# A change to a kernel

A Trainium2 kernel in Tile. Each change is traced through the code before it is run; then its result is given, and at the end why.

## The inputs

From the reference program:

~~~python
kernel_name = 'mk_gnn_resnorm_d1_gnn_r16_466f2a'
~~~

The reference program's inputs, by name, type and shape:

~~~text
x: float32 [3125, 128]
src: int32 [100000]
dst: int32 [100000]
edge_type_5: int32 [100000]
L0_gnn_W_Q: float32 [5, 8, 128, 16]
L0_gnn_W_K: float32 [5, 8, 128, 16]
L0_gnn_W_V: float32 [5, 8, 128, 16]
L0_gnn_attn_bias: float32 [5, 8]
L0_gnn_out_proj_w: float32 [128, 128]
L0_gnn_out_proj_b: float32 [128]
L0_gnn_ln_gamma: float32 [128]
L0_gnn_ln_beta: float32 [128]
~~~

## The kernel

This version passes the check below. Parts that the changes do not touch are left out, as marked.

~~~python
import math
from contextlib import ExitStack
import concourse.bass as bass
import concourse.tile as tile
from concourse import mybir
from concourse._compat import with_exitstack
from concourse.masks import make_identity
# ... lines 8 to 13 stand in the diff
PSUM = bass.MemoryType.PSUM
DRAM = bass.MemoryType.DRAM
P = 128
N = 3125
NT = 25
NP = NT * P
R = 5
HEADS = 8
HD = 16
H = 128
# ... lines 24 to 29 left out
SW = H + 2 * HEADS
J = 34
# ... lines 32 to 36 left out
GE = 512
T = GE // P
NGR = -(-E // GE)
HG = 99
HR = NGR - HG
G3 = 3
STEPS = [NGR % G3] + [G3] * (NGR // G3)
NST = len(STEPS)
G0 = [sum(STEPS[:k]) for k in range(NST + 1)]
AT = [(k, i) for k in range(NST) for i in range(STEPS[k])]
WN = 25
WR = WN * R
# ... lines 49 to 54 stand in the diff
SEG = 64
WIDE = GE + 2 * SEG
MW = WIDE + 2
MP = -(-MW // 64) * 64
OPEN = 2.0 ** -100
PADS = GE - SEG - (E - (NGR - 1) * GE) + (2 * HG - NGR) * (GE - SEG)
PW = H + HEADS
# ... lines 62 to 72 left out
B0 = [0] + [T * g + 1 for g in G0[1:-1]] + [NT0]
# ... lines 74 to 92 left out
):
# ... lines 94 to 101 left out
    n_bad = nc.values_load(n_bad_i[0:1, 0:1], min_val=0, max_val=1 << 22)
# ... lines 103 to 107 left out
def slack(b):
    n = min(P * b, N)
    e = E * n / N
    return int(5.0 * max(e * (1 - e / E), 0.0) ** 0.5) + 16 if 0 < n < N else 0
def full_at(b):
    last = P * E // N * (b + 1) + slack(b + 1)
    return -(-min(E, last) // GE) - 1 if b < NT - 1 else NGR - 1
def tiles_of(g):
    return -(-min(GE, E - g * GE) // P)
def block_of(g):
    return min(
        b for b in range(NT)
        if b == NT - 1 or P * E // N * (b + 1) - slack(b + 1) >= min(E, (g + 1) * GE)
# ... lines 121 to 123 left out
):
    nc = tc.nc
    def behind(gather, other):
        if other is not None:
            tc.add_manual_dep(
# ... lines 129 to 131 left out
                reason="leave",
# ... lines 133 to 135 left out
    dram = ctx.enter_context(tc.tile_pool(name="dram", bufs=1, space=DRAM))
    kv_d = dram.tile([((NT - 1) * P + 64) * R, KVW], F32, name="kv_d")
    q_d = dram.tile([NP * R * 3, H], BF16, name="q_d")
    key_d = dram.tile([NGR, GE], BF16, name="key_d")
# ... lines 140 to 147 left out
    first15 = keep("first15", [1, NGR * T], I32)
    oT = keep("oT", [P, N + WN])
# ... lines 150 to 164 left out
    load = pre.enter_context(tc.tile_pool(name="load", bufs=1))
    pps = pre.enter_context(tc.tile_pool(name="pps", bufs=1, space=PSUM))
    work = pre.enter_context(tc.tile_pool(name="work", bufs=2))
    zero = load.tile([P, GE], BF16, name="zero")
    nc.vector.memset(zero, 0.0)
    none = pps.tile([P, GE], F32, name="none", tag="pr", bufs=4)
    def busy(n):
        for _ in range(n):
# ... lines 173 to 180 left out
    at, step = T * G0[EARLY0 + 1] * P, T * G3 * P
# ... lines 182 to 187 left out
    def load_x(c0, c1, queue=nc.sync):
# ... lines 189 to 209 left out
    def load_rows(name, a, pad):
        t = load.tile([HG, 2, GE], I32, name=name)
        nc.vector.memset(t[:, 1, :], pad)
        nc.sync.dma_start(t[:, 0, :], a[: HG * GE].rearrange("(g i) -> g i", i=GE))
        nc.sync.dma_start(
            t[: HR - 1, 1, :], a[HG * GE : (NGR - 1) * GE].rearrange("(g i) -> g i", i=GE)
        )
        return t
    def last_row(t, a):
        rest = E - (NGR - 1) * GE
        nc.sync.dma_start(
            t[HR - 1 : HR, 1, :rest], a[(NGR - 1) * GE :].rearrange("(g i) -> g i", g=1)
        )
    mid = SEG + 1
    dst_w = load.tile([HG, 2, mid + GE + SEG], I32, name="dst_w")
    nc.vector.memset(dst_w[:, 1, :], FAR)
    nc.vector.memset(dst_w[:, 0, :mid], -1)
    def rows_of(first, n):
        return bass.AP(
            tensor=dst.tensor, offset=dst.offset + first * GE - mid, ap=[[GE, n], [1, mid + GE + SEG]]
# ... lines 230 to 232 left out
    dst_r = dst_w[:, :, mid : mid + GE]
# ... lines 234 to 238 left out
    nc.sync.dma_start(
        dst_w[0:1, 0, mid:], dst[: GE + SEG].rearrange("(g i) -> g i", g=1)
    )
    rest = E - (NGR - 1) * GE
    nc.sync.dma_start(
        dst_w[HR - 1 : HR, 1, : mid + rest],
        dst[(NGR - 1) * GE - mid :].rearrange("(g i) -> g i", g=1),
# ... lines 246 to 274 left out
    def lowest(i):
        if i == 0:
            nc.vector.memset(lo, 0.0)
        for b in range(i, NT - 1, 4):
            a, e = (full_at(b + j) + 1 if b + j < NT - 1 else NGR for j in range(2))
            if a < e:
                nc.vector.memset(lo[:, a:e], float(P * (b + 1)))
    def highest(i):
        for b in range(i, NT, 4):
            mine = [g for g in range(NGR) if block_of(g) == b]
            if mine:
                nc.vector.memset(hi[:, mine[0] : mine[-1] + 1], float(P * (b + 1) - 1))
    def clear(i):
        n = -(-(N + WN) // 4)
        nc.vector.memset(oT[:, i * n : min((i + 1) * n, N + WN)], 0.0)
# ... lines 290 to 295 left out
    def early_types():
        nc.vector.tensor_scalar(
            nkx, early_turned_up("early_typ", early_typ), -float(P), row_of,
# ... lines 299 to 304 left out
    def early_gather(n, leave=None):
        for _ in range(n):
# ... lines 307 to 309 left out
            behind(
# ... lines 311 to 316 left out
                leave,
            )
    early_gather(LEAD)
    def turn(b):
        tp = pps.tile([P, P], F32, name="tp", tag="tr", bufs=2)
        nc.tensor.transpose(tp, xn[:, b, :], ident)
        xT = work.tile([P, P], F32, name="xT", bufs=6)
        (nc.vector.tensor_copy if b == 0 else nc.scalar.copy)(xT, tp)
        return xT
    kv_to = wkv.rearrange("h r s (k d) -> h s r k d", d=HD)
    q_to = wq.rearrange("h r (k d) -> h r k d", d=HD)
    for n, d0 in enumerate(range(0, HD, 4)):
        if n == 2:
            xT = {b: turn(b) for b in range(2)}
        wp = pps.tile([P, 4, 2, R, HEADS], F32, name="wp", tag="pr", bufs=4)
        for d in range(4):
            nc.tensor.transpose(
                wp[:, d].rearrange("h s r k -> h (s r k)"), wn[:, d0 + d :: HD],
                ident[: 2 * R * HEADS, : 2 * R * HEADS],
            )
        for s in range(2):
            (nc.scalar.copy if n % 2 else nc.vector.tensor_copy)(
                kv_to[:, s, :, :, d0 : d0 + 4], wp[:, :, s].rearrange("h d r k -> h r k d")
            )
    held = {}
# ... lines 342 to 345 left out
    def query_weights(d0):
        wnq = held["wnq"]
        wp = pps.tile([P, 8, R, HEADS], F32, name="wpq", tag="wp", bufs=2)
        for d in range(8):
            nc.tensor.transpose(
                wp[:, d].rearrange("h r k -> h (r k)"), wnq[:, d0 + d :: HD],
                ident[: R * HEADS, : R * HEADS],
            )
        nc.scalar.copy(q_to[:, :, :, d0 : d0 + 8], wp.rearrange("h d r k -> h r k d"))
# ... lines 355 to 358 left out
    def begins():
        ends = load.tile([HG, 2, T + 1], F32, name="ends")
        nc.vector.tensor_copy(ends[:, :, :T], dst_r[:, :, ::P])
        nc.vector.tensor_copy(ends[:, :, T], dst_r[:, :, GE - 1])
        for s in range(2):
            n = HR if s else HG
            rows = pps.tile([P, HG, T], F32, name="rows", tag="wp", bufs=2)[0:1, :n]
            tails = pps.tile([P, HG], F32, name="tails", tag="tr", bufs=2)[0:1, :n]
            for t in range(T):
                nc.tensor.matmul(
                    rows[:, :, t], ends[:, s, t : t + 1], ident[:HG, :n], start=True, stop=True
                )
            nc.tensor.matmul(tails, ends[:, s, T:], ident[:HG, :n], start=True, stop=True)
# ... lines 372 to 378 stand in the diff
            marks.append(nc.vector.tensor_copy(lrf[:, 0, g], tails))
            if s:
                at = NTILE - 1 - HG * T
                nc.vector.tensor_copy(lrf[:, 0, NGR - 1 :], lr)
                nc.vector.tensor_tensor(
                    last, lrf[:, 0, NGR - 1 :],
                    rows.rearrange("o g t -> o (g t)")[:, at : at + 1], op=ALU.subtract,
                )
        nc.vector.memset(first15[:, NTILE:], 0)
# ... lines 388 to 395 left out
    def spills():
        nc.vector.scalar_tensor_tensor(
            gap[:, 1:], gap[:, 1:], float(R), nkey[:, T - 1, : NGR - 1],
# ... lines 399 to 427 left out
    def lanes():
# ... lines 429 to 435 left out
        nc.vector.scalar_tensor_tensor(
            rsum, five, -float(R), rsum, op0=ALU.is_gt, op1=ALU.mult
# ... lines 438 to 442 left out
    def table(b, xT):
# ... lines 444 to 447 left out
        for n, (c0, c1) in enumerate(((0, 4), (4, 8), (8, 10))):
            pr = pps.tile([P, 4, H], F32, name="pr", tag="pr", bufs=4)
            nc.tensor.matmul(
                pr[:, : c1 - c0, :], xT, wf[:, c0:c1, :], start=True, stop=True
# ... lines 452 to 457 left out
            done = (c0, c1) if b == NT - 1 else (0, c1)
            if b == NT - 1 or c1 == 2 * R:
                nc.sync.dma_start(
                    rows[:, done[0] * H : done[1] * H],
                    kvs[:n_, done[0] : done[1]].rearrange("p s h -> p (s h)"),
                )
    kvrow = load.tile([HG, 2, GE], F32, name="kvrow")
    keyr = load.tile([HG, 2, GE], F32, name="keyr")
    near = load.tile([HG, 2, T], F32, name="near")
    typr = load.tile([HG, 2, GE], F32, name="typr")
    def keys_a():
# ... lines 469 to 471 left out
        for s in range(2):
            nc.vector.tensor_scalar(
                keyr[:, s, :], dst_r[:, s, :], basef[:, s : s + 1], float(R),
                op0=ALU.subtract, op1=ALU.mult,
            )
        nc.vector.tensor_copy(near, keyr[:, :, ::P])
# ... lines 478 to 481 left out
    def keys_b():
        nc.vector.tensor_tensor(keyr, keyr, typ_r, op=ALU.add)
        keyb = load.tile([HG, 2, GE], BF16, name="keyb")
        nc.vector.tensor_tensor(
            keyb.rearrange("g s (t i) -> g (s t) i", i=P),
            keyr.rearrange("g s (t i) -> g (s t) i", i=P),
            near.rearrange("g s t -> g (s t)")[:, :, None].to_broadcast([HG, 2 * T, P]),
# ... lines 489 to 491 left out
    def keys_c():
        nc.vector.scalar_tensor_tensor(
            kvrow.rearrange("g s i -> g (s i)"), src_r.rearrange("g s i -> g (s i)"), float(R),
# ... lines 495 to 522 left out
    def put_typ(ep, s, r):
        n = HR if s else HG
        mark = nc.vector.tensor_scalar(
            shut[:, r, s * HG * T : (s * HG + n) * T],
            ep[:, :n].rearrange("p g t -> p (g t)"), float(r), SHUT,
# ... lines 528 to 531 left out
    srt = load.tile([HG, 2, GE], BF16, name="srt")
    def sorted_rows():
        nc.vector.tensor_tensor(
            srt[:, :, : GE - 1], dst_r[:, :, : GE - 1], dst_r[:, :, 1:], op=ALU.is_gt
        )
    def count_rows():
        nc.vector.tensor_reduce(vio[:HG, 0:1], srt[:, :, : GE - 1], AX.XY, ALU.add)
    def short_rows():
        nc.vector.tensor_tensor(
            srt[:, :, : GE - SEG], dst_r[:, :, : GE - SEG], dst_r[:, :, SEG:], op=ALU.is_equal
        )
    def count_short():
        nc.vector.tensor_reduce(vio[:HG, 1:2], srt[:, :, : GE - SEG], AX.XY, ALU.add)
    def wide_ends():
        nc.vector.tensor_tensor(lrf[:, 1, :], lrf[:, 0, :], frf, op=ALU.subtract)
        nc.vector.tensor_scalar(
            lrf[:, 1, :], lrf[:, 1, :], float(WN - 1), None, op0=ALU.is_gt, op1=ALU.add,
# ... lines 549 to 562 left out
    def short_tiles():
# ... lines 564 to 567 left out
        nc.vector.tensor_scalar(
            spans, spans, float(QN - 1), None, op0=ALU.is_gt, op1=ALU.add,
            accum_out=vio[:HG, 6:7],
        )
    def short_end():
        nc.vector.tensor_scalar(
            vio[0:1, 7:8], last, float(QN - 1), None, op0=ALU.is_gt
        )
    def checks():
# ... lines 577 to 579 left out
        nc.vector.tensor_scalar_add(n_bad_i, vio[0:1, 0:1], -float(PADS + 1))
# ... lines 581 to 588 left out
    def late_x():
        load_x(20, NT - 1)
        nc.sync.dma_start(xn[: N - full, NT - 1, :], x[full:])
    side = {
# ... lines 593 to 613 left out
        22: [lambda: spot(0)],
    }
    def store_rows(b, q3):
        nc.sync.dma_start(
            q_d[b * P * R * 3 : (b + 1) * P * R * 3, :].rearrange("(p c) h -> p (c h)", c=3 * R),
            q3.rearrange("p r s h -> p (r s h)"),
        )
    first_q = 4
    live = {}
    def groups(k):
        return range(G0[k], G0[k + 1]) if 0 <= k < NST else ()
    def starts(table, a, b, engine):
        _, at = nc.values_load_multi_w_load_instructions(
# ... lines 627 to 633 stand in the diff
    SPE, ACTE = mybir.EngineType.SP, mybir.EngineType.Activation
    def fetch_keys(k):
        n = B0[k + 1] - B0[k]
        live["kt", k] = kt = ahead.tile([3 * QR, TB * P], BF16, name="kt", bufs=1)
        keys = key_d.rearrange("g e -> (g e)")[B0[k] * P : B0[k + 1] * P]
        nc.sync.dma_start(kt[:, : n * P], keys.partition_broadcast(3 * QR))
    def spot(k):
        n = (B0[k + 1] - B0[k]) * P
        hot = ahead.tile([3 * QR, TB * P], BF16, name="hot", bufs=1)
        kt = live.pop(("kt", k))
        for a in range(0, n, T * P):
            b = min(a + T * P, n)
            if n - b == P:
                b = n
            made = nc.vector.tensor_scalar(
                hot[:, a:b], kt[:, a:b], row_in[: 3 * QR], None, op0=ALU.is_equal
            )
            if b == n:
                break
        live["hot", k] = hot
# ... lines 654 to 663 stand in the diff
        nc.tensor.transpose(tp, xn[:, b, :], ident)
        made["xt", b] = xt = work.tile([P, P], F32, name="xT", bufs=6)
        nc.scalar.copy(xt, tp)
        made["q3", b] = work.tile([P, R, 3, H], BF16, name="q3", tag="kvs", bufs=4)
    def product_q(b, c0, c1):
        n_ = c1 - c0
        pr = pps.tile([P, 4, H], F32, name="pr", tag="pr", bufs=4)
        nc.tensor.matmul(pr[:, :n_], made["xt", b], wq[:, c0:c1, :], start=True, stop=True)
        made["pr", b, c0] = pr[:, :n_]
        nc.scalar.copy(made["q3", b][:, c0:c1, 0, :], pr[:, :n_])
    def parts_q(b, c0, c1):
        pr, q3 = made["pr", b, c0], made["q3", b][:, c0:c1]
# ... lines 676 to 680 left out
    for b in range(NT):
        if b + 2 < NT:
            xT[b + 2] = turn(b + 2)
        table(b, xT.pop(b))
        for f in side.get(b, ()):
# ... lines 686 to 692 left out
    for n, (b, c0, c1) in enumerate(halves):
# ... lines 694 to 696 left out
        for h in halves[max(n - 1, 0) : n] + (halves[-1:] if n == len(halves) - 1 else []):
            parts_q(*h)
            if h[1]:
                store_rows(h[0], made["q3", h[0]])
# ... lines 701 to 713 left out
    ps = ctx.enter_context(tc.tile_pool(name="ps", bufs=1, space=PSUM))
    late = kv_tile("kv_late", KVB - KVA)
    mid = ps.tile([P, 4 * P], F32, name="mid")
    qe = ps.tile([P, T * G3, H], F32, name="qe")
    fin = ps.tile([P, 4 * P], F32, name="fin")
    flow = ctx.enter_context(tc.tile_pool(name="flow", bufs=2))
    def place(k):
        at = k % KVB
        return (early, at * T * G3) if at < KVA else (late, (at - KVA) * T * G3)
    def runs(a, b):
        out_ = []
        for q in range(a, b):
# ... lines 726 to 728 left out
            if out_ and out_[-1][0] is kv and out_[-1][2] == at:
# ... lines 730 to 734 left out
    assert max(early_at) < NST - 1
    tiles = [
# ... lines 737 to 740 left out
        for k in range(NST)
    ]
    issued = []
    def gather(leave=None, n=1):
        for q in sum(tiles, [])[len(issued) :][: max(n, 0)]:
            ((kv, at, _),) = runs(q, q + 1)
            behind(
# ... lines 748 to 753 left out
                leave,
            )
            issued.append(q)
    def point(k, j, leave):
        at = k + (j + 1) / POINTS
        at += KV_LEAD - (KV_LEAD - KV_LOW) * min(max(at / (NST - 3), 0.0), 1.0)
        whole = min(int(at), NST)
        n = sum(len(t) for t in tiles[:whole])
        if whole < NST:
            n += int((at - whole) * len(tiles[whole]) + 1e-6)
        gather(leave, n - len(issued))
    def turn_q(b):
        tp = mid[:, 3 * P :]
        nc.tensor.transpose(tp, xn[:, b, :], ident)
        live["tp", b] = tp
    def turned(b):
        live["xT", b] = xT = flow.tile([P, P], F32, name="xTq", bufs=1)
        nc.scalar.copy(xT, live.pop(("tp", b)))
    def queries(b, c0, c1):
        if c0 == 0:
            live["q3", b] = flow.tile([P, R, 3, H], BF16, name="q3", bufs=2)
        pr = fin[:, : (c1 - c0) * H].rearrange("p (c h) -> p c h", h=H)
        nc.tensor.matmul(pr, live["xT", b], wq[:, c0:c1, :], start=True, stop=True)
        live["pr", b, c0] = pr, live["q3", b][:, c0:c1], c1 - c0
    def first_part(b, c0):
        pr, q3, n = live["pr", b, c0]
        nc.scalar.copy(q3[:, :, 0, :], pr)
    def remainder(b, c0):
        pr, q3, n = live.pop(("pr", b, c0))
        nc.vector.tensor_tensor(pr, pr, q3[:, :, 0, :], op=ALU.subtract)
        live["rem", b, c0] = pr, q3
    def second_part(b, c0):
        rem, q3 = live["rem", b, c0]
        nc.scalar.copy(q3[:, :, 1, :], rem)
# ... lines 788 to 790 left out
    def store_q(b):
        live.pop(("xT", b))
        store_rows(b, live.pop(("q3", b)))
    def fetch_masks(k):
        live["mk", k] = mk = flow.tile([L3, MW], BF16, name="mk", bufs=2)
        for i, g in enumerate(groups(k)):
# ... lines 797 to 799 left out
    def spread_q(k):
        hot, qw = live.pop(("hot", k)), live.pop(("qw", k))
        n = B0[k + 1] - B0[k]
        dest = [qe[:, j, :] for j in range(min(n, T * G3))]
        if k == 0:
            live["qe0"] = qe0 = fin[:, :H]
            dest = [qe0] + dest
        for j in range(n):
            spread = nc.tensor.matmul(
                dest[j], hot[:, j * P : (j + 1) * P], qw[:, j, :], start=True, stop=True
            )
        return spread
    def heads(a):
        return a.rearrange("p g (k d) -> p g k d", d=HD)
    def products(k, c0=0, c1=None):
        a, b = B0[k] + c0, B0[k + 1] if c1 is None else B0[k] + c1
# ... lines 816 to 822 left out
        for kv, c0, c1 in runs(a, b):
            m = n + c1 - c0
            made = nc.vector.tensor_tensor(
# ... lines 826 to 828 left out
        return made
    def piece(k, g):
        n = len(groups(k))
        c0, c1 = T * g, min(T * (g + 1), B0[k + 1] - B0[k])
        a, b = B0[k] + c0, B0[k] + c1
        made = products(k, c0, c1)
        lg = qe[:, c0, : (b - a) * HEADS].rearrange("p (t k) -> p t k", k=HEADS)
        m = 0
        for kv, d0, d1 in runs(a, b):
            summed = nc.vector.tensor_reduce(
                lg[:, m : m + d1 - d0], heads(kv[:, d0:d1, :H]), AX.X, ALU.add
            )
            m += d1 - d0
        into = lanes_of(k).rearrange("p (u j) r k -> p j u r k", u=T)
        closed(into[:, g + 1 : g + 2, : b - a], lg, a)
        if b - a < T:
            nc.vector.memset(lanes_of(k)[:SEG, (T - 1) * (G3 + 1) + n], 0.0)
        return made, summed
    def lanes_of(k):
        if ("lx", k) not in live:
            live["lx", k] = flow.tile([P, T * (G3 + 1), R, HEADS], F32, name="lx", bufs=2)
        return live["lx", k]
# ... lines 851 to 857 stand in the diff
            ),
            shut[:, :, q0 : q0 + n].rearrange("p r n -> p n r")[:, :, :, None].to_broadcast(
                [P, n, R, HEADS]
            ).rearrange("p (g u) r k -> p g u r k", g=m),
            op=ALU.add,
        )
    def logits(k):
        n = len(groups(k))
        lx = lanes_of(k)
        into = lx.rearrange("p (u j) r k -> p j u r k", u=T)
        a, m = max(B0[k], 1), B0[k + 1] - max(B0[k], 1)
        if k == 0:
            l0 = spare[:, T * G3 :]
            ((kv, c0, c1),) = runs(0, 1)
            nc.vector.tensor_reduce(l0, heads(kv[:, c0:c1, :H]), AX.X, ALU.add)
            closed(into[:, 0:1, T - 1 :], l0, 0)
            nc.vector.memset(lx[P - SEG :, (T - 2) * (G3 + 1)], 0.0)
        lg = spare[:, :m]
        n = 0
        for kv, c0, c1 in runs(a, B0[k + 1]):
            made = nc.vector.tensor_reduce(
                lg[:, n : n + c1 - c0], heads(kv[:, c0:c1, :H]), AX.X, ALU.add
            )
            n += c1 - c0
        live["lg", k] = lg
        return made
    def closed_lanes(k):
        n, lg, lx = len(groups(k)), live.pop(("lg", k)), live["lx", k]
# ... lines 886 to 896 stand in the diff
            lanes_of(k + 1)
            new, old = (
                live["lx", j].rearrange("p (u j) r k -> p u j (r k)", u=T)[:, T - 2 :]
                for j in (k + 1, k)
            )
            nc.scalar.copy(new[:, :, 0], old[:, :, n])
        del live["lx", k]
    def turned_lanes(k, c, p, w, t, j):
        n = len(groups(k))
        j += (t + T - 1) % T * (G3 + 1)
        nc.tensor.transpose(
            live["lt", k][: n * LANES, c : c + w],
# ... lines 909 to 911 left out
    def backward_masks(k):
        n = len(groups(k)) * LANES
        at = live["lt", k][:n, SEG + WIDE :]
        nc.scalar.copy(at, live["mk", k][:n, 2:].bitcast(F32))
        live["mb", k] = at.bitcast(BF16)
    def turn_logits(k):
# ... lines 918 to 920 left out
        turned_lanes(k, 2 * SEG + GE, 0, SEG, 0, 1)
    def early_places(k):
        e = early_at[k]
        live["diag"] = at = flow.tile([P, R * P], F32, name="diag", bufs=1)
        nc.scalar.activation(at, wide_at, AF.Abs, bias=nkx[:, e : e + 1], scale=1.0)
        nc.scalar.activation(at, at, AF.Relu, bias=1.0, scale=-1.0)
    def early_turn(k, lt):
        e, at = early_at[k], live.pop("diag")
        for c0, c1 in ((0, GE), (GE, R * P)):
            nc.tensor.matmul(lt[:, c0:c1], xg[:, e, :], at[:, c0:c1], start=True, stop=True)
        live["xr"] = flow.tile([P, R * P], F32, name="xr", bufs=1)
    def early_turned(lt):
        nc.scalar.copy(live["xr"], lt[:, : R * P])
    def early_rows(k):
        xr = live.pop("xr")
        live["rows"] = rows = mid[:, P : 3 * P]
        for r in range(R):
            nc.tensor.matmul(
                rows, xr[:, r * P : (r + 1) * P], wkv[:, r].rearrange("h s c -> h (s c)"),
                start=(r == 0), stop=(r == R - 1),
            )
    def early_keep(k):
        ((kv, c0, _),) = runs(B0[k + 1] - 1, B0[k + 1])
        nc.scalar.copy(kv[:, c0, :], live.pop("rows"))
    def scans(k):
        n = len(groups(k)) * LANES
        mk, lt = live.pop(("mk", k)), live["lt", k][:n, SEG : SEG + WIDE]
        live["run", k] = run = flow.tile([L3, WIDE], F32, name="run", bufs=1)
        there = nc.vector.tensor_tensor_scan(
            run[:n], mk[:n, 1 : WIDE + 1], lt, -BIG, op0=ALU.add, op1=ALU.max
        )
        masks = live.pop(("mb", k), mk[:n, 2:])
        back = nc.vector.tensor_tensor_scan(
            run[:n, SEG:][:, ::-1], masks[:, SEG:][:, ::-1], run[:n, SEG:][:, ::-1],
            -BIG, op0=ALU.add, op1=ALU.max,
        )
        return there, back
    def less_max(k):
# ... lines 959 to 965 stand in the diff
    def exps(k):
        n = len(groups(k)) * LANES
        ls = live["ls", k]
        nc.scalar.activation(ls[:n], ls[:n], AF.Exp, scale=-0.25)
    def turn_exps(k):
        n = len(groups(k))
# ... lines 972 to 980 left out
    def weights(k):
        n = T * len(groups(k))
        live["wv", k] = wv = flow.tile([P, T * G3, PW], F32, name="wv")
        return nc.scalar.copy(wv[:, :n, H:], live["ex", k])
    def weigh(k, g0=0, g1=None):
        a, b = T * g0, T * (len(groups(k)) if g1 is None else g1)
        wv, ex = live["wv", k], live["ex", k]
        kv, at = place(k)
        return nc.vector.tensor_tensor(
            heads(wv[:, a:b, :H]), heads(kv[:, at + a : at + b, H:]),
            ex[:, a:b, :, None].to_broadcast([P, b - a, HEADS, HD]), op=ALU.mult,
        )
    def places(g):
        k, i = AT[g]
        if k == NST - 1:
            at = end_slot()[:, i * T * WR :][:, : T * WR].rearrange("p (t w) -> p t w", t=T)
        else:
            at = flow.tile([P, T, WR], F32, name="at", bufs=5)
# ... lines 999 to 1005 left out
    def sums(g):
        k, i = AT[g]
        pp = live.get(("total", k, i))
        if pp is None:
            pp = total(k)[:, i]
        at, wv = live.pop(("at", g)), live["wv", k]
# ... lines 1012 to 1025 left out
    def both(k):
        if ("both", k) not in live:
            live["both", k] = ps.tile([P, G3 * (PW + HEADS + WN)], F32, name="both")
# ... lines 1029 to 1031 left out
    def norm(k):
        n, pp = len(groups(k)), total(k)
        tot = live["both", k][:, G3 * PW : G3 * (PW + HEADS)].rearrange("p (g c) -> p g c", g=G3)[:WR, :n]
        begun = nc.vector.tensor_scalar_add(tot, pp[:WR, :n, H:PW], 1e-12)
        den = flow.tile([WR, G3, HEADS], F32, name="den", bufs=1)[:, :n]
        nc.vector.reciprocal(den, tot)
        o5 = flow.tile([WR, G3, H], F32, name="o5", bufs=1)
        ended = nc.vector.tensor_tensor(
            o5[:, :n].rearrange("p g (k d) -> p g k d", d=HD),
            pp[:WR, :n, :H].rearrange("p g (k d) -> p g k d", d=HD),
            den[:, :, :, None].to_broadcast([WR, n, HEADS, HD]),
            op=ALU.mult,
        )
        live["o5", k] = o5
        live.pop(("both", k))
        return begun, ended
    def last_norm(pp, tot, i):
        n = pp.shape[1]
        if i == 0:
            live["den"] = flow.tile([WR, G3, HEADS], F32, name="den", bufs=1)
            live["o5", NST - 1] = flow.tile([WR, G3, H], F32, name="o5", bufs=1)
        den, o5 = live["den"][:, i : i + n], live["o5", NST - 1][:, i : i + n]
# ... lines 1054 to 1061 left out
    def last_nodes(room, i, at):
        for j, f in enumerate(at, i):
            nodes = room[:, (j - i) * WN : (j - i + 1) * WN]
            nc.tensor.matmul(nodes, live["o5", NST - 1][:, j], rsum[:WR], start=True, stop=True)
        for j, f in enumerate(at, i):
            nc.scalar.copy(oT[:, bass.ds(f, WN)], room[:, (j - i) * WN : (j - i + 1) * WN])
    def relations(k):
        o5 = live.pop(("o5", k))
        live["nodes", k] = nodes = mid[:, : G3 * WN].rearrange("p (g w) -> p g w", g=G3)
        for i, g in enumerate(groups(k)):
            nc.tensor.matmul(nodes[:, i], o5[:, i], rsum[:WR], start=True, stop=True)
    def by_node(k):
        for i, f in enumerate(starts(first, G0[k], G0[k + 1], ACTE)):
            nc.scalar.copy(oT[:, bass.ds(f, WN)], live["nodes", k][:, i])
    def end_slot():
        kv, at = place(NST - 4)
# ... lines 1078 to 1082 left out
    def lifted(b):
        n = min(P, N - b * P)
# ... lines 1085 to 1087 left out
    def project(b):
        n = min(P, N - b * P)
# ... lines 1090 to 1097 left out
    def pair():
        return flow.tile([P, 2, nc.vector.BN_AGGR_DIM], F32, name="mv", bufs=4)
    def moments(mv, h, n):
        stats = flow.tile([P, nc.vector.BN_STATS_DIM], F32, name="stats")
        nc.vector.bn_stats(stats[:n], h)
        nc.vector.bn_aggr(mv[:n], stats[:n])
    def shifted(b):
        n = min(P, N - b * P)
        if ("mv", b) not in live:
            live["mv", b] = pair()
            nc.vector.memset(live["mv", b], 0.0)
        xb = xn[:, b, :]
        nc.vector.tensor_tensor(xb[:n], xb[:n], beta_t[:n], op=ALU.add)
    def residual(b):
        n = min(P, N - b * P)
        xb = xn[:, b, :]
        if b >= NT - len(ends):
            xb = ends[b - NT + len(ends)]
        h = flow.tile([P, H], F32, name="h", bufs=1)
        nc.vector.tensor_tensor(h[:n], live.pop(("pj", b))[:n], xb[:n], op=ALU.add)
        moments(live["mv", b][:, 0, :], h[:n], n)
        live["h", b] = h
    def roots(b, c0=0, c1=2, last=False):
        sd = flow.tile([P, 2], F32, name="sd")
        if last:
            nc.scalar.activation(
                sd[:, c0:c1], live["mv", b][:, c0:c1, 1], AF.Sqrt, bias=eps_t, scale=1.0
            )
            live["sd", b] = sd, c0, c1, True
            return
        nc.scalar.activation(
            sd[:, c0:c1], live["mv", b][:, c0:c1, 1], AF.Ln, bias=eps_t, scale=1.0
        )
        nc.scalar.activation(sd[:, c0:c1], sd[:, c0:c1], AF.Exp, bias=newton_t, scale=-0.5)
        live["sd", b] = sd, c0, c1, False
    def norms(b):
        sd, c0, c1, last = live.pop(("sd", b))
        mv = live["mv", b]
        near = flow.tile([P, 2], F32, name="near")[:, c0:c1]
        sd_ = sd[:, c0:c1]
        if last:
            nc.vector.reciprocal(sd_, sd_)
        else:
            nc.vector.scalar_tensor_tensor(
                near, mv[:, c0:c1, 1], LN_EPS, sd_, op0=ALU.add, op1=ALU.mult
            )
            nc.vector.scalar_tensor_tensor(near, near, -1.0, sd_, op0=ALU.mult, op1=ALU.mult)
            nc.vector.scalar_tensor_tensor(
                sd_, near, 3.0 * NEWTON**2, sd_, op0=ALU.add, op1=ALU.mult
            )
        if b < NT and c0 == 0:
            n = min(P, N - b * P)
            h = live.pop(("h", b))
            nc.vector.scalar_tensor_tensor(
                h[:n], h[:n], mv[:n, 0, 0:1], gamma_t[:n], op0=ALU.subtract, op1=ALU.mult
            )
            y = flow.tile([P, H], F32, name="y")
            nc.vector.scalar_tensor_tensor(
                y[:n], h[:n], sd[:n, 0:1], xn[:n, b, :], op0=ALU.mult, op1=ALU.add
            )
            if ("mv", b + 1) not in live:
                live["mv", b + 1] = pair()
                nc.vector.memset(live["mv", b + 1], 0.0)
            nxt = live["mv", b + 1]
            moments(nxt[:, 1, :], y[:n], n)
            live["y", b] = y
        if b and c1 == 2:
            n = min(P, N - (b - 1) * P)
            z = flow.tile([P, H], F32, name="z")
            nc.vector.tensor_scalar(
                z[:n], live.pop(("y", b - 1))[:n], mv[:n, 1, 0:1], sd[:n, 1:2],
                op0=ALU.subtract, op1=ALU.mult,
            )
            live["z", b - 1] = z
    def store_z(b):
        n = min(P, N - b * P)
# ... lines 1174 to 1176 left out
        if m < n:
            nc.scalar.dma_start(out[b * P + m : b * P + n, :], z[m:n, :])
    done_at = {b: AT[full_at(b)][0] + 2 for b in range(NT)}
    for b in range(1, NT):
        done_at[b] = max(done_at[b], done_at[b - 1] + 2)
    begun = max(b for b in range(NT) if done_at[b] < NST)
    block_at = {k: b for b, k in done_at.items() if b < begun}
# ... lines 1184 to 1190 stand in the diff
    q_at = {k: b for b, k in q_from.items()}
    gather(n=len(tiles[0]))
    assert len(marks) >= len(tiles[1]) + len(tiles[2])
    for leave in marks[: len(tiles[1]) + len(tiles[2])]:
        gather(leave)
    fetch_rows(0)
    fetch_rows(1)
    fetch_masks(0)
    fetch_masks(1)
    spread_q(0)
    spot(1)
    fetch_keys(2)
    fetch_rows(2)
    def take(k):
        if k + 2 < NST:
            fetch_masks(k + 2)
        if k + 3 < NST:
            fetch_keys(k + 3)
            fetch_rows(k + 3)
    def half(k):
# ... lines 1211 to 1221 stand in the diff
        def sum_next():
# ... lines 1223 to 1308 stand in the diff
            load_lift()
        if rooted:
            store_z(rooted - 1)
    k = NST - 1
    rest = [begun, begun + 1, begun + 2]
    g = list(groups(k))
    assert rest[-1] == NT - 1 and done_at[begun - 1] < k - 1 and done_at[begun] < k
    assert full_at(rest[1]) < G0[k] and len(g) == G3 and len(issued) == NTILE - EARLY
    assert k not in early_at and not {k, k - 1} & set(block_at)
    assert not {k, k - 1, k - 2, k - 3} & set(q_at)
    ahead_g = list(groups(k - 1))
    live["lt", k] = lt = ps.tile([P, T * GE // 2], F32, name="lt")
    for i in range(G3 - 1):
        piece(k, i)
    weigh(k - 1)
    norm(k - 2)
    piece(k, G3 - 1)
    for _ in range(2):
        nc.tensor.matmul(
            lt[:, :GE], ident, wq[:, : GE // H, :], start=True, stop=True
# ... lines 1329 to 1333 left out
    relations(k - 2)
    by_node(k - 2)
    sums(ahead_g[1])
    places(g[0])
    scans(k)
    sums(ahead_g[2])
    for _ in range(2):
# ... lines 1341 to 1343 left out
    less_max(k)
    exps(k)
    shifted(begun)
    residual(begun)
    turn_exps(k)
    weights(k)
# ... lines 1350 to 1352 left out
    live["total", k, G3 - 1] = lt[:, :PW]
    for i in range(G3):
        weigh(k, i, i + 1)
    sums(g[0])
    places(g[2])
    norm(k - 1)
    for b in rest[1:]:
        lifted(b)
        shifted(b)
    roots(begun, last=True)
    sums(g[1])
    relations(k - 1)
    by_node(k - 1)
    norms(begun)
# ... lines 1367 to 1381 left out
    last_norm(lt[:, None, :PW], lt[:WR, None, PW : PW + HEADS], n)
    project(rest[1])
    last_nodes(mid[:, P:], 0, f[:n])
    last_nodes(lt[:, GE:], n, f[n:])
    residual(rest[1])
    roots(rest[1], last=True)
    project(rest[2])
    norms(rest[1])
    store_z(begun)
    residual(rest[2])
    roots(rest[2], last=True)
    norms(rest[2])
    store_z(rest[1])
    roots(NT, 1, 2, last=True)
    norms(NT)
# ... lines 1397 to 1415 left out
):
    nc = tc.nc
    const = ctx.enter_context(tc.tile_pool(name="const", bufs=1))
    dram = ctx.enter_context(tc.tile_pool(name="dram", bufs=1, space=DRAM))
    ps = ctx.enter_context(tc.tile_pool(name="ps", bufs=1, space=PSUM))
# ... lines 1421 to 1432 left out
    load = load_ctx.enter_context(tc.tile_pool(name="load", bufs=1))
# ... lines 1434 to 1449 left out
    nc.scalar.dma_start(x_t[: N - full, NT - 1, :], x[full:])
# ... lines 1451 to 1466 left out
    before = const.tile([P, P], F32, name="before")
    nc.vector.tensor_scalar(before, step_i, 0.0, None, op0=ALU.is_gt)
# ... lines 1469 to 1477 left out
    nc.vector.scalar_tensor_tensor(
        pay[:, :, 0], typ_t, float(NP), src_t, op0=ALU.mult, op1=ALU.add
    )
    nc.vector.scalar_tensor_tensor(
        pay[:, :, 1], typ_t, float(NP), dst_t, op0=ALU.mult, op1=ALU.add
    )
    def scatter(table, group):
        for j in range(C):
            st = nc.gpsimd.indirect_dma_start(
                out=table[:, :],
# ... lines 1488 to 1499 left out
    def rank_by_digit(n_values):
# ... lines 1501 to 1503 left out
        with tc.For_i(0, n_values, 1):
            nc.vector.tensor_scalar(here, digit, value, None, op0=ALU.is_equal)
            nc.vector.tensor_tensor_scan(run, ones_c, here, 0.0, op0=ALU.mult, op1=ALU.add)
            both = ps.tile([P, 2], F32, name="small", tag="small", bufs=2)
# ... lines 1508 to 1531 left out
    def transposed(in_, name):
        t = ps.tile([P, P], F32, name=name, tag="tr", bufs=2)
# ... lines 1534 to 1536 left out
    with tc.tile_pool(name="proj", bufs=2) as proj:
# ... lines 1538 to 1552 left out
        for i in range(NT):
            xT = proj.tile([P, P], F32, name="xT")
            nc.vector.tensor_copy(xT, transposed(x_t[:, i, :], "xT_ps"))
# ... lines 1556 to 1558 left out
            for n, (b0, b1) in enumerate(((0, 4), (4, 7), (7, 11), (11, 15))):
                pr = ps.tile([P, 4, H], F32, name="pr", bufs=3)
                nc.tensor.matmul(pr[:, : b1 - b0, :], xT, w[:, b0:b1, :], start=True, stop=True)
# ... lines 1562 to 1574 left out
    with tc.tile_pool(name="hist", bufs=2) as hist:
# ... lines 1576 to 1580 left out
        table = ps.tile([P, P], F32, name="table", tag="acc")
        for g in range(NG):
# ... lines 1583 to 1590 left out
            for j in range(J):
                nc.tensor.matmul(
                    table,
# ... lines 1594 to 1599 left out
        nc.vector.tensor_copy(n_edges, table)
        ends = ps.tile([P, 2, P], F32, name="ends", tag="acc")
# ... lines 1602 to 1612 left out
        nc.vector.tensor_scalar_add(last_i, last, float(EP))
# ... lines 1614 to 1621 left out
    with tc.tile_pool(name="flow", bufs=2) as flow:
        old = None
        for g in range(NG):
            j0 = g * J
            q = flow.tile([P, J, QW], F32, name="q")
            kv = flow.tile([P, J, KVW], F32, name="kv")
# ... lines 1628 to 1637 left out
            st = flow.tile([P, J, SW], F32, name="st")
# ... lines 1639 to 1642 left out
            lg = flow.tile([P, J, HEADS], F32, name="lg")
            nc.vector.tensor_reduce(
                lg, q[:, :, :H].rearrange("p j (k d) -> p j k d", k=HEADS), AX.X, ALU.add
            )
            nc.vector.tensor_tensor(lg, lg, q[:, :, H:], op=ALU.add)
            for k in range(HEADS):
                nc.vector.tensor_tensor_scan(
                    m[:, :, k],
                    rs,
                    lg[:, :, k],
                    0.0 if old is None else old[:, J - 1, H + HEADS + k : H + HEADS + k + 1],
# ... lines 1654 to 1657 left out
            ex = flow.tile([P, 2, J, HEADS], F32, name="ex")
            nc.vector.tensor_tensor(ex[:, 1], lg, m, op=ALU.subtract)
            if old is None:
                nc.vector.memset(ex[:, 0, 0, :], 0.0)
            else:
                nc.vector.tensor_tensor(
                    ex[:, 0, 0, :], old[:, J - 1, H + HEADS :], m[:, 0, :], op=ALU.subtract
# ... lines 1665 to 1682 left out
            for c in range(H + HEADS):
                k = c // HD if c < H else c - H
                nc.vector.tensor_tensor_scan(
# ... lines 1686 to 1688 left out
                    0.0 if old is None else old[:, J - 1, c : c + 1],
# ... lines 1690 to 1693 left out
            old = st
        nc.vector.tensor_copy(trail, old[:, J - 1, :])
    with tc.tile_pool(name="carry", bufs=1) as carry:
# ... lines 1697 to 1700 left out
        same = carry.tile([P, P], F32, name="same")
# ... lines 1702 to 1730 left out
        came = ps.tile([P, H + HEADS], F32, name="came", tag="acc")
# ... lines 1732 to 1749 left out
        new = carry.tile([P, SW], F32, name="new")
        nm = new[:, H + HEADS :]
# ... lines 1752 to 1757 left out
        for t, a, n in ((new, got, 0), (add, came, 1)):
# ... lines 1759 to 1767 left out
        nc.vector.tensor_tensor(new[:, : H + HEADS], new[:, : H + HEADS], add, op=ALU.add)
        nc.gpsimd.indirect_dma_start(
            out=states[:, :],
            out_offset=bass.IndirectOffsetOnAxis(ap=end_i, axis=0),
            in_=new,
            in_offset=None,
        )
    with tc.tile_pool(name="node", bufs=3) as node:
# ... lines 1776 to 1784 left out
        for i in range(NT):
# ... lines 1786 to 1809 left out
            pj = ps.tile([P, H], F32, name="pj", tag="pr", bufs=3)
# ... lines 1811 to 1821 left out
            n = min(P, N - i * P)
# ... lines 1823 to 1837 left out
def kernel(**inputs):
# ... lines 1839 to 1849 left out
    args.append(nc.dram_tensor("out_0", (N, H), F32, kind="ExternalOutput").ap())
# ... lines 1851 to 1854 left out
~~~

## The check

Each version is built for the chip and then run in the instruction-level simulator with its race detector on. The run must end, and the outputs must be finite and agree with the reference within bounds. A version can fail by a data race, a semaphore race, a deadlock, NaN or inf, wrong values, a read of memory that it has not written, or a refusal by the build. The simulator fills memory that was never written with NaN and refuses most reads of bytes that still belong to an earlier tile. Tile gives a tile its slot at its first write; tiles of one tag take their slots in the order in which the code first writes them, while other ready work may be reordered; a deadlock over slots is found when the kernel is built. The race detector takes semaphore waits and drains, with what follows from them, as order. Queue order serves between TensorE's matmuls and transposes, except in the row-tile case below; on another engine it does not order a compute instruction's write after an earlier compute instruction's read, whatever the distance. It also counts as data races, when nothing orders them, two engines on one PSUM bank and 32-partition quadrant, reads included; two matmuls from different row tiles of one tiling mode into one bank and quadrant; and two Pool instructions in which different Q7 cores both read or both write the same 16 partitions, the cores being counted from each operand's start partition. A wait on an engine's compute instruction covers its earlier compute instructions. Most reads of SBUF or PSUM bytes last written under another tensor's name are refused, padding included.

## Change 1, to the kernel above

~~~diff
--- before.py
+++ after.py
@@ -8,6 +8,7 @@
 F32 = mybir.dt.float32
 BF16 = mybir.dt.bfloat16
 I32 = mybir.dt.int32
+U8 = mybir.dt.uint8
 AF = mybir.ActivationFunctionType
 ALU = mybir.AluOpType
 AX = mybir.AxisListType
@@ -49,6 +50,7 @@
 RH = 3
 QN = 8
 QR = QN * R
+ROWB = 2 * H
 NTILE = -(-E // P)
 LANES = R * HEADS
 L3 = G3 * LANES
@@ -372,7 +374,7 @@
             g = slice(s * HG, s * HG + n)
             nc.vector.tensor_scalar_mul(
                 first15[:, s * HG * T : (s * HG + n) * T], rows.rearrange("o g t -> o (g t)"),
-                float(R * 3),
+                float(R * 3 * ROWB),
             )
             marks.append(nc.vector.tensor_copy(first[:, g], rows[:, :, 0]))
             nc.vector.tensor_copy(frf[:, g], rows[:, :, 0])
@@ -627,7 +629,7 @@
             table[0:1, a:b],
             engines=[engine],
             min_val=0,
-            max_val=(N - 1) * (R * 3 if table is first15 else 1),
+            max_val=(N - 1) * (R * 3 * ROWB if table is first15 else 1),
             skip_runtime_bounds_check_because="destinations are nodes",
         )
         return at
@@ -654,10 +656,12 @@
         return made
     def fetch_rows(k):
         live["qw", k] = qw = ahead.tile([3 * QR, TB, H], BF16, name="qw", bufs=3)
-        for a in range(B0[k], B0[k + 1], T):
-            b = min(a + T, B0[k + 1])
-            for j, f in enumerate(starts(first15, a, b, SPE)):
-                nc.sync.dma_start(qw[:, a + j - B0[k], :], q_d[bass.ds(f, 3 * QR), :])
+        bytes_ = q_d.rearrange("n h -> (n h)").bitcast(U8)
+        for j, f in enumerate(starts(first15, B0[k], B0[k + 1], SPE)):
+            nc.sync.dma_start(
+                qw[:, j, :].bitcast(U8),
+                bytes_[bass.ds(f, 3 * QR * ROWB)].rearrange("(p h) -> p h", h=ROWB),
+            )
     made = {}
     def turned_q(b):
         tp = pps.tile([P, P], F32, name="tp", tag="tr", bufs=2)
@@ -851,7 +855,7 @@
     spare = qe[:, 2 * T, : (T * G3 + 1) * HEADS].rearrange("p (t k) -> p t k", k=HEADS)
     def closed(a, lg, q0):
         n, m = lg.shape[1], a.shape[1]
-        nc.vector.tensor_tensor(
+        return nc.vector.tensor_tensor(
             a,
             lg[:, :, None, :].to_broadcast([P, n, R, HEADS]).rearrange(
                 "p (g u) r k -> p g u r k", g=m
@@ -886,11 +890,12 @@
         into = lx.rearrange("p (u j) r k -> p j u r k", u=T)
         a, m = max(B0[k], 1), lg.shape[1]
         if m == T * n:
-            closed(into[:, 1 : n + 1], lg, a)
+            made = closed(into[:, 1 : n + 1], lg, a)
         else:
             closed(into[:, 1:n], lg[:, : T * (n - 1)], a)
-            closed(into[:, n : n + 1, : T - 1], lg[:, T * (n - 1) :], a + T * (n - 1))
+            made = closed(into[:, n : n + 1, : T - 1], lg[:, T * (n - 1) :], a + T * (n - 1))
             nc.vector.memset(lx[:SEG, (T - 1) * (G3 + 1) + n], 0.0)
+        return made
     def pass_on(k):
         n = len(groups(k))
         if k + 1 < NST:
@@ -959,7 +964,7 @@
         n = len(groups(k)) * LANES
         lt, run = live.pop(("lt", k)), live.pop(("run", k))
         live["ls", k] = ls = flow.tile([L3, GE], F32, name="ls", bufs=1)
-        nc.vector.scalar_tensor_tensor(
+        return nc.vector.scalar_tensor_tensor(
             ls[:n], run[:n, SEG : SEG + GE], floor[:n], lt[:n, 2 * SEG : 2 * SEG + GE],
             op0=ALU.max, op1=ALU.subtract,
         )
@@ -1184,7 +1189,7 @@
     q_from = {}
     for b in range(first_q, NT):
         q = T * min(g for g in range(NGR) if min(block_of(g) + 1, NT - 1) >= b)
-        q_from[b] = max(k for k in range(NST) if B0[k] <= q) - 6
+        q_from[b] = max(k for k in range(NST) if B0[k] <= q) - 7
     for b in range(NT - 2, first_q - 1, -1):
         q_from[b] = min(q_from[b], q_from[b + 1] - 2)
     assert q_from[first_q] >= 0
@@ -1211,11 +1216,11 @@
         if k - 1 in q_at:
             return q_at[k - 1], 0, RH
         return (q_at[k - 2], RH, R) if k - 2 in q_at else (None, 0, 0)
-    weighted = None
+    lt = None
     for k in range(NST - 1):
         new, old = k >= 1, k >= 2
-        q0, (q, c0, c1), (q1, d0, _) = q_at.get(k), half(k), half(k - 1)
-        done, rooted = block_at.get(k), block_at.get(k - 1)
+        q0, (q, c0, c1), (q1, d0, d1) = q_at.get(k), half(k), half(k - 1)
+        done, summed_up, rooted = (block_at.get(k - i) for i in range(3))
         place_g, sum_g = list(groups(k - 1)), list(groups(k - 1))
         def place_next():
             return places(place_g.pop(0)) if place_g else None
@@ -1223,86 +1228,86 @@
             if sum_g:
                 sums(sum_g.pop(0))
         soon, near = k + 2 in early_at, k + 1 in early_at
-        if q1 is not None:
-            second_part(q1, d0)
         if near:
             early_turned(lt)
-        live["lt", k] = ps.tile([P, T * GE // 2], F32, name="lt")
+        live["lt", k] = lt = ps.tile([P, T * GE // 2], F32, name="lt")
         backward_masks(k)
-        if new:
-            weighted = weights(k - 1)
         place_next()
-        if near:
-            early_rows(k + 1)
-        if soon:
-            early_places(k + 2)
+        if q1 is not None:
+            first_part(q1, d0)
         if k < NST - 2:
             point(k - 1, 6, products(k))
-            point(k - 1, 7, weighted)
-            point(k - 1, 8, logits(k))
-            closed_lanes(k)
+            point(k - 1, 7, logits(k))
+            point(k - 1, 8, closed_lanes(k))
         else:
             places(G0[k])
             for g in range(G3 - 1):
                 piece(k, g)
             made, summed = piece(k, G3 - 1)
-            point(k - 1, 6, made)
-            point(k - 1, 7, weighted)
+            point(k - 1, 7, made)
             point(k - 1, 8, summed)
         turn_logits(k)
+        kept = spread_q(k + 1)
+        if old:
+            for j, leave in enumerate(norm(k - 2)):
+                point(k - 1, 9 + j, leave)
+        else:
+            point(k - 1, 10, kept)
+        if summed_up is not None:
+            residual(summed_up)
+        if old:
+            relations(k - 2)
+        if soon:
+            early_places(k + 2)
+        if near:
+            early_rows(k + 1)
+        if q0 is not None:
+            turn_q(q0)
+        if q1 is not None:
+            remainder(q1, d0)
+        if k + 2 < NST:
+            point(k, 0, spot(k + 2))
+        if rooted is not None:
+            norms(rooted)
+        if q1 is not None:
+            second_part(q1, d0)
+        if new:
+            weights(k - 1)
+        placed = place_next()
+        pass_on(k)
+        if near:
+            early_keep(k + 1)
+        point(k, 1, weigh(k - 1) if new else placed)
+        sum_next()
+        for j, leave in enumerate(scans(k)):
+            point(k, 2 + j, leave)
+        place_next()
+        sum_next()
+        if old:
+            by_node(k - 2)
+        if q0 is not None:
+            turned(q0)
+        point(k, 4, less_max(k))
         if q1 is not None:
             third_part(q1, d0)
-            if d0:
-                store_q(q1)
-        kept = spread_q(k + 1)
-        point(k - 1, 9, kept)
-        point(k - 1, 10, weigh(k - 1) if new else kept)
-        if old:
-            for j, leave in enumerate(norm(k - 2)):
-                point(k, j, leave)
-            relations(k - 2)
-        if rooted is not None:
-            norms(rooted)
-        pass_on(k)
-        place_next()
-        if near:
-            early_keep(k + 1)
-        if old:
-            by_node(k - 2)
+        if done is not None:
+            shifted(done)
         sum_next()
-        if q is not None:
-            queries(q, c0, c1)
-            first_part(q, c0)
-        for j, leave in enumerate(scans(k)):
-            point(k, 2 + j, leave)
-        sum_next()
+        exps(k)
         if k == done_at[begun]:
             project(begun)
         if done is not None:
             project(done)
-        lt = live["lt", k]
-        less_max(k)
-        exps(k)
-        if q0 is not None:
-            turn_q(q0)
-        placed = place_next()
-        if q0 is not None:
-            turned(q0)
-        if k + 2 < NST:
-            point(k, 4, spot(k + 2))
-        point(k, 5, placed)
-        if done is not None:
-            shifted(done)
-        if q is not None:
-            remainder(q, c0)
-        if done is not None:
-            residual(done)
         if soon:
             early_turn(k + 2, lt)
         turn_exps(k)
-        sum_next()
-        if done is not None:
-            roots(done)
+        if q is not None:
+            queries(q, c0, c1)
+        if summed_up is not None:
+            roots(summed_up)
+        point(k, 5, None)
+        if q1 is not None and d0:
+            store_q(q1)
         take(k)
         if k == NST - 2:
             weights(k)
~~~

### Trace

1. Hunks in diff order.
- `U8` and `ROWB = 2 * H` = 256 are added.
- `first15` holds node × 15 × 256 instead of node × 15, and the bound in `starts` follows.
- `fetch_rows` loads all of a step's registers at once and reads a byte view of `q_d` into byte views of `qw`.
- `closed`, `closed_lanes` and `less_max` return their instruction.
- `q_from` is 7 steps ahead instead of 6.
- The main loop is reordered. It touches PSUM `lt` (2 banks), `mid` (1), `fin` (1), `qe` (3) and `both` (1), and the tags `xTq`, `q3`, `h`, `mv`, `sd`, `wv`, plus the kv ring.

2. Byte offsets. The largest start is 3124 × 3840 = 11,996,160, below 2^24. The Trainium skill says VectorE computes in fp32 and is exact only below 2^24, so the product is exact. A fetch covers 120 × 256 = 30,720 bytes, ending at 12,026,880 at most. `q_d` holds 3200 × 15 × 256 = 12,288,000 bytes, so it stays inside. Padding tiles scale FAR as well, but `nc.vector.memset(first15[:, NTILE:], 0)` rewrites them.

3. Shapes. `qw[:, j, :].bitcast(U8)` is [120, 256], and the source rearranges to [120, 256] with h=256. No cast takes place, so SP may issue it. The tensor name is still `q_d`. Up to 12 registers are now live on SP instead of 4; the size of the register file is not printed.

4. `q_from[first_q] >= 0`. Taking E = 100000 (consistent with HG=99), NGR = 196 and NST = 66. Block 3 starts at group 22, since slack(3) = 535 and (12288−535)/512 = 22.9. So q = 88, and the last k with 4(3k−2)+1 ≤ 88 is 7, giving 7−7 = 0. Block 5: group 30, k = 10, value 3, and 3−2 = 1 does not pull block 4 below 0. The assert holds exactly, with no margin.

5. Query pipeline. With `q_at[k0]=b`: `turn_q` and `turned` at k0; `queries(b,0,3)` at the end of k0+1; first, remainder, second and third parts in k0+2; `queries(b,3,5)` at the end of k0+2; its parts and `store_q` in k0+3. `fin[:, :384]` is rewritten only after `third_part`. The second half is ordered after the first. `store_q` at k0+3 precedes `take(k0+3)`, which fetches step k0+6, while block b is first needed at step k0+7 or later. The extra step in `q_from` pays for the later store.

6. Does `xTq`, with bufs=1, jam? The spacing of `q_at` can be 2. At k0+2 `turned(new)` stands before `queries(b,3,5)`, the last reader of the old tile. The new ACT copy must wait for that matmul. The matmul needs the old xT, `wq` and `fin` after `third_part`; none of these needs the new copy. `turn_exps` and `project` need `ls`, `oT` and their PSUM destinations, not the new xT. Other ready work may pass the waiting copy, and the next writer of `mid` after it, `relations`, is in the next trip. No cycle appears; only a stall.

7. `q3` has bufs=2: when b+1 gets its first write at k0+4, b was stored at k0+3. Closed.

8. Block epilogues. `project(done)` at k, `residual` and `roots` at k+1, `norms` at k+2. Does the last one fall off the loop? full_at(21)=176 gives step 59, done_at 61; full_at(22)=184 gives step 62, done_at 64; block 23 gives 66. So begun = 22. Block 21 has residual at 62 and norms at 63, within `range(65)`; `store_z(20)` follows. Asserts hold: 64 < 65, 61 < 64.

9. `pj` now lives across `turn_exps(k)` and the query matmul into the next trip. The placement is left out. In the code before, `project(begun)` at k=64 was followed by `turn_exps(64)` and read only in the epilogue's `residual(begun)`, so the begun block's `pj` does not share bytes with `ex`, and that of the other blocks likely does not either. The old order also kept a query's `fin` data live across `project`, so they are disjoint too. `residual(summed_up)` stands before `early_rows` and `turn_q`, which write `mid`. Likely closed from both sides.

10. `h` bufs=1: written at done+1, last read at done+2; the next comes at done+3 at the earliest. `mv`: `norms(b-1)` runs no later than trip done(b), ahead of `shifted(b)`, which creates it only if absent. `roots(b)` comes a trip later, so both halves are written.

11. Sums and places: three `place_next` and three `sum_next` calls serve G3=3, each place before its sum. `weights(k-1)` and `weigh(k-1)` precede the first sum. `norm(k-2)` pops `both` before `total(k-1)` is written; `relations` reads `o5` afterwards, and `by_node` follows.

12. `lt`: `early_turned(lt)` reads the previous tile before the new one; `early_turn` writes after `less_max`. `lt = None` is reached by a read only if step 1 is early, which would have been an unbound name before. `spread_q(k+1)` follows `closed_lanes(k)`, the last reader of `spare`, and `spot(k+2)` follows `spread_q(k+1)`, which empties `hot`.

13. Gather ring. `weigh(k-1)` moved from before `point(k-1,10)` to before `point(k,1)`. The calls at (k-1,10) and (k,0) now precede the read of step k-1's values. Could they overwrite slot (k-1) mod KVB? They do if `at` passes k-1+KVB. With POINTS = 11, `at` before the read rises from k−1+10/11 to k+1/11, plus the lead. KV_LEAD, KVB and POINTS are left out, so about 2/11 step of spare lead is required and cannot be checked. An overwrite would give finite wrong values. `place(NST - 4)` serving as `end_slot` shows at least four slots.

14. Points pass instructions or None: `placed` is None at k=0, and `behind` tests `other is not None`. The last point (NST−2, 5) issues the same count as before, so the `len(issued)` assert keeps its value.

15. Weighing. No printed line gives a certain fault. The riskiest accesses are the kv read in the later `weigh(k-1)` (lead unseen) and the `xTq` slot, closed by `queries` not needing the new copy. The forecast is a pass, with wrong values from the ring as the main alternative.

Verdict before the run: it passes the check (chance of passing: 66 in 100).

### Result

The version deadlocked.

~~~text
DeadlockException: Deadlock detected!
Tile xTq_2845 (needed by I-2846, InstTensorCopy from kernel.py::775) is waiting for a slot of tag 'xTq' (without tag= or offset=, a tile's tag is its name) of pool 'flow' (bufs=1); all of that tag's slots are held by xTq_2450.
If the tiles on a line above must be live at the same time, raise bufs= for their tag or give some of them another tag.
  line 1856, in kernel: with tile.TileContext(nc) as tc:
~~~

## Trying a fix

Step 6 of the trace looked at this very slot and called it only a stall. `turned` writes `xTq` with `bufs=1`: `xTq_2845`, first written by copy I-2846, needs the slot that `xTq_2450` holds. `q_from` lets blocks stand two trips apart, and then one trip runs `turned(q0)` ahead of `queries(q, RH, R)`, the old tile's last reader. The old loop had them the other way round. The matmul itself reads only the old tile, so the closing edge is likely a PSUM bank or queue-order one through `project` or `turn_exps`, whose placements are left out. The repair tried here puts the last reader before the new first write. Since `queries` refills `fin`, `third_part` has to go ahead of it. Moving `turned` to the trip's end would instead leave `tp` in `mid` across unseen writers; a second buffer would take unseen space.

~~~diff
--- before.py
+++ after.py
@@ -1286,9 +1286,11 @@
         if old:
             by_node(k - 2)
+        if q1 is not None:
+            third_part(q1, d0)
+        if q is not None:
+            queries(q, c0, c1)
         if q0 is not None:
             turned(q0)
         point(k, 4, less_max(k))
-        if q1 is not None:
-            third_part(q1, d0)
         if done is not None:
             shifted(done)
@@ -1302,6 +1304,4 @@
             early_turn(k + 2, lt)
         turn_exps(k)
-        if q is not None:
-            queries(q, c0, c1)
         if summed_up is not None:
             roots(summed_up)
~~~

Every reader of the old `xTq` now precedes the new copy, so program order itself satisfies the slot. The old loop also issued `queries` before `project` and `turn_exps` and read `fin` after them, so their bytes should stay apart. No tile is added. The risk is what the deadlock hid: `relations` and `turn_q` write `mid` before `weigh(k - 1)` reads `ex`, whose place is unseen, and the gather ring's lead is unseen too. Chance of passing: 73 in 100.

The patched version passed the check.

The pass confirms that the order of `queries` and `turned` was the fault; it does not show which edge closed the cycle, where the try guessed at left-out lines. Of the two `xTq` tiles the matmul reads only the old one, but it also reads `wq` and writes `fin`. The patch cures the fault, giving up the change's late `queries`. A second buffer in `turned` is another possible place to mend; the free space is not printed. The patched version was not run on a chip.

## Why change 1 failed

Deciding rule, from the stated check and the message: a slot frees only after its tile's last reader, so with `bufs=1` the next tile's first write must not hold back anything that this reader needs.

Before the change `queries(q, c0, c1)` stood ahead of `turned(q0)` in each trip, so one slot sufficed even with blocks two steps apart. The patch cures the fault for the check by restoring that order.

On a chip. The build stops while the instructions are being ordered, so no program exists and nothing reaches a chip.

The trace in hindsight. Step 6 found the place and the two-step spacing, then closed it with "Other ready work may pass the waiting copy" and "No cycle appears; only a stall". That other work may be reordered does not promise that everything the matmul needs will be. The step checked mainly whether those instructions need the new copy's data, and not what order on a PSUM bank or an engine's queue adds. Its statement that the next writer of `mid` is `relations`, in the next trip, was not supported either: the destinations of `project` and `turn_exps`, which stand between `turned` and `queries`, are in left-out lines.

The printed loop gives `turned(q0)`, `exps(k)`, `turn_exps(k)`, `queries(q, c0, c1)`, and the removed lines show the opposite order of `queries` and `turned`. Setting these beside `bufs=1` shows a first write now ahead of the previous tile's last read, enough to rank this first. Step 15 did rank the slot among the riskiest accesses, but repeated the error by calling it closed.

Step 13's ring suspicion was not this failure. The patched version keeps the same order of `weigh` and the `point` calls around it and passed, so it did not bite there.

To carry over. When a loop is reordered, compare for each tag the new tile's first write with the last read of the tile whose slot it takes, at the smallest spacing; with `bufs=1` that is the tile just before. If the write now comes first, follow everything that the last read waits for, through data, PSUM banks and queue order, before calling it a stall.
